# A change to a kernel

A Trainium2 kernel in raw Bass for eight cores. Each change is traced through the code before it is run; then its result is given, and at the end why.

## The inputs

From the reference program:

~~~python
kernel_name = 'mk_prb_d1_jaxref_1024_7db675'
def setup_inputs(seed: int = 0):
    np.random.seed(seed)
    _w = jnp.asarray
    def _L0_attn_setup():
        import jax, jax.numpy as jnp
        import numpy as np
        D_MODEL = 1024
        N_HEADS = 16
        D_LATENT = 256
        HEAD_DIM = D_MODEL // N_HEADS
        def apply_rope(x):
            B, T, H, D = x.shape
            inv_freq = 1.0 / 10000.0 ** (jnp.arange(0, D, 2, dtype=jnp.float32) / D)
            t = jnp.arange(T, dtype=jnp.float32)
            freqs = t[:, None] * inv_freq[None, :]
            sin_f = jnp.sin(freqs)[None, :, None, :]
            cos_f = jnp.cos(freqs)[None, :, None, :]
            x1, x2 = jnp.split(x, 2, axis=-1)
            return jnp.concatenate([x1 * cos_f - x2 * sin_f, x1 * sin_f + x2 * cos_f], axis=-1)
        key = jax.random.key(seed)
        ks = jax.random.split(key, 10)
        B, T = (4, 4096)
        s = lambda fan_in: 1.0 / np.sqrt(fan_in)
        return {'x': jax.random.normal(ks[0], (B, T, D_MODEL), dtype=jnp.float32), 'Wq': jax.random.normal(ks[1], (D_MODEL, D_MODEL), dtype=jnp.float32) * s(D_MODEL), 'bq': jnp.zeros((D_MODEL,), jnp.float32), 'Wdown': jax.random.normal(ks[2], (D_MODEL, D_LATENT), dtype=jnp.float32) * s(D_MODEL), 'bdown': jnp.zeros((D_LATENT,), jnp.float32), 'Wup': jax.random.normal(ks[3], (D_LATENT, 2 * D_MODEL), dtype=jnp.float32) * s(D_LATENT), 'bup': jnp.zeros((2 * D_MODEL,), jnp.float32), 'Wout': jax.random.normal(ks[4], (D_MODEL, D_MODEL), dtype=jnp.float32) * s(D_MODEL), 'bout': jnp.zeros((D_MODEL,), jnp.float32)}
    _L0_attn_in = _L0_attn_setup()
    def _L0_ffn_setup():
        import jax, jax.numpy as jnp
        import numpy as np
        B, S, H, E = (2, 8192, 1024, 8)
        SCALE = 0.5
        key = jax.random.key(seed)
        k1, k2 = jax.random.split(key)
        x = jax.random.normal(k1, (B, S, H), dtype=jnp.float32)
        gate_w = jax.random.normal(k2, (E, H), dtype=jnp.float32) * 0.02
        coeff = SCALE * (1.0 + 0.05 * jnp.arange(E, dtype=jnp.float32))
        expert_w = coeff[:, None, None] * jnp.eye(H, dtype=jnp.float32)
        return {'x': x, 'gate_w': gate_w, 'expert_w': expert_w}
    _L0_ffn_in = _L0_ffn_setup()
    _d = {
        "L0_attn_x": _L0_attn_in["x"],
        "L0_attn_Wq": _L0_attn_in["Wq"],
        "L0_attn_bq": _L0_attn_in["bq"],
        "L0_attn_Wdown": _L0_attn_in["Wdown"],
        "L0_attn_bdown": _L0_attn_in["bdown"],
        "L0_attn_Wup": _L0_attn_in["Wup"],
        "L0_attn_bup": _L0_attn_in["bup"],
        "L0_attn_Wout": _L0_attn_in["Wout"],
        "L0_attn_bout": _L0_attn_in["bout"],
        "L0_ffn_gate_w": _L0_ffn_in["gate_w"],
        "L0_ffn_expert_w": _L0_ffn_in["expert_w"],
    }
    _x0 = _d["L0_attn_x"]
    _d["L0_attn_x"] = jax.random.normal(jax.random.fold_in(jax.random.key(seed), 1), (16, 4096, 1024), dtype=_x0.dtype)
    del _x0
    return _d
~~~

## The kernel

This version passes the check below. Parts that the changes do not touch are left out, as marked.

~~~python
import numpy as np
from contextlib import ExitStack
import concourse.bass as bass
import concourse.mybir as mybir
F32 = mybir.dt.float32
BF16 = mybir.dt.bfloat16
I32 = mybir.dt.int32
U32 = mybir.dt.uint32
AF = mybir.ActivationFunctionType
ALU = mybir.AluOpType
AX = mybir.AxisListType
D = 1024
TT = 256
BIG = float(2**30)
EPS = 1e-5
NOROW = 1000000.0
# ... lines 17 to 24 stand in the diff
        for name in ORDER:
            tile = k - 2 if name[0] == "W" else k
            if name[0] == "P":
# ... lines 28 to 32 left out
def build_core(NT):
    ntok = NT*TT
    NS = NT*2
    NB = NS + 7
    NQ = NT*4
    nc = bass.Bass("TRN2", target_bir_lowering=False)
    dram = lambda name, shape, dt, kind: nc.dram_tensor(name, shape, dt, kind=kind).ap()
# ... lines 40 to 49 left out
    ew_d = dram("ew", [8, D, D], F32, "ExternalInput")
    out_d = dram("out", [ntok, D], F32, "ExternalOutput")
    WeB_d = dram("WeB", [8, D, D], BF16, "Internal")
    WeT_d = dram("WeT", [8, 8, 128, D], BF16, "Internal")
# ... lines 54 to 57 left out
    E = ctx.enter_context
    sb = lambda name, shape, dt: E(nc.sbuf_tensor(name, shape, dt))
    identb = sb("identb", [128, 128], BF16)
    epsc = sb("epsc", [128, 1], F32)
    SC = sb("SC", [128, NS*16], F32)
    XN = [sb(f"XN{h}", [128, D], F32) for h in range(2)]
    HI = [sb(f"HI{h}", [128, D], BF16) for h in range(2)]
    LO = [sb(f"LO{h}", [128, D], BF16) for h in range(2)]
    iotaE = sb("iotaE", [128, 8], F32)
    iotaK = sb("iotaK", [128, NS], F32)
    iotaR = sb("iotaR", [128, 128], F32)
    iotaB = sb("iotaB", [128, NB], F32)
    tokv = sb("tokv", [128, NS], F32)
    itmp = sb("itmp", [128, 128], I32)
    Ltri = sb("Ltri", [128, 128], BF16)
    ones = sb("ones", [128, 128], BF16)
    m8 = sb("m8", [128, NS], F32)
    e8 = sb("e8", [128, NS], F32)
# ... lines 76 to 78 left out
    pos = sb("pos", [128, NS], F32)
    posi = sb("posi", [128, NS], I32)
    pbi = sb("pbi", [128, NS], I32)
    pbf = sb("pbf", [128, NS], F32)
    prf = sb("prf", [128, NS], F32)
    ebw = sb("ebw", [1, 8*NB], F32)
    ebf = sb("ebf", [1, NB], F32)
    ebi = sb("ebi", [1, NB], I32)
    tbl = sb("tbl", [128, NB], F32)
    tbn = sb("tbn", [128, NB], F32)
# ... lines 89 to 108 stand in the diff
    bqc = s1("bqc", [128, 8], F32)
    bkr = s1("bkr", [128, 8], F32)
    bk8 = s1("bk8", [128, 8], F32)
    bdc = s1("bdc", [128, 2], F32)
    BNS = s1("BNS", [128, 24], F32)
    MV = s1("MV", [128, 4], F32)
    RS = s1("RS", [128, 2], F32)
    LV = s1("LV", [128, 2], F32)
    warm = s1("warm", [128, 1], F32)
    NM = s1("NM", [128, 32], F32)
# ... lines 119 to 125 stand in the diff
    GW = Kx[1][0:8, 0:2048].bitcast(F32)
    GWh, GWl = Qx[1][0:8, 0:D], Qx[1][0:8, D:2*D]
    p1.close()
    WeS = [sb(f"WeS{kc}", [128, 8, D], BF16) for kc in range(8)]
    GTr = [sb(f"GTr{r}", [128, D], BF16) for r in range(3)]
    Gr = [HI[0], HI[1], LO[0], LO[1]] + [sb(f"Gr{r}", [128, D], BF16) for r in range(2)]
    Rr = [sb(f"Rr{r}", [128, D], F32) for r in range(NG)]
    ps = lambda name, shape, dt: E(nc.psum_tensor(name, shape, dt))
    SB = [ps(f"SB{r}", [128, 512], F32) for r in range(2)]
    AVB = ps("AVB", [128, 512], F32)
    DB = [ps(f"DB{r}", [128, 512], F32) for r in range(3)]
    PTB = ps("PTB", [128, 1024], BF16)
    TB = ps("TB", [128, 1024], BF16)
    U = unit_numbers(NT)
    sem = lambda name: E(nc.semaphore(name))
    s_c = sem("const_step"); s_id = sem("identity_done"); s_mk = sem("masks_done"); s_const = sem("const_done"); s_mkst = sem("mask_stored")
    s_wq = [sem(f"wq_loaded{j}") for j in range(4)]; s_wdn = sem("wdown_loaded"); s_wuk = sem("wupk_loaded"); s_wuv = sem("wupv_loaded")
    s_wo = sem("wout_loaded"); s_bias = sem("bias_loaded"); s_gf = sem("gate_loaded"); s_brow = sem("bout_rows_loaded"); s_bv = sem("v_bias_rows_loaded")
    s_bk8 = sem("bk8_done"); s_gt = sem("gate_split"); s_gtt = sem("gate_transposed"); s_gte = sem("gate_T_evacuated"); s_x = [sem(f"x_loaded{r}") for r in range(XR)]
    s_bn = sem("bn_done"); s_mv = sem("mean_var_done"); s_lv = sem("ln_var_done"); s_rs = sem("rstd_done"); s_xn = sem("xn_done"); s_xa = sem("x_plus_xn"); s_xs = sem("xsum_done")
    s_hi = sem("hi_done"); s_lo = sem("lo_done")
    s_his = [sem(f"hi_stored{h}") for h in range(2)]
    s_tt = sem("x_transposed"); s_tev = sem("xT_evacuated")
    s_dense = sem("dense_done"); s_df = [sem(f"dense_evacuated{b}") for b in range(3)]
    s_qmv = sem("q_odd_moved"); s_kmv = sem("k_odd_moved"); s_qmk = sem("q_mask_back"); s_kmk = sem("k_mask_back")
    s_vst = [sem(f"v_stored{h}") for h in range(2)]; s_v8 = [sem(f"v8_loaded{h}") for h in range(2)]
    s_smm = sem("scores_done"); s_max = sem("max_done"); s_sub = sem("max_subtracted"); s_exp = sem("exp_done")
    s_sum = sem("p_summed"); s_rd = sem("recip_done"); s_v0 = sem("v_zeros_done")
    s_scl = sem("p_scaled"); s_pt = sem("p_transposed"); s_ptev = sem("pT_evacuated")
    s_av = sem("av_done"); s_avev = sem("av_evacuated")
# ... lines 156 to 162 stand in the diff
    s_sc = [sem(f"rows_scattered{r}") for r in range(NG)]
    s_bt = sem("block_transposed"); s_btev = sem("block_T_evacuated"); s_bm = sem("block_mm"); s_badd = sem("block_added")
    block = E(nc.Block())
    def q_cols(b, grp):
# ... lines 167 to 177 stand in the diff
        g.memset(epsc[:, :], EPS)
        g.memset(Ltri[:, :], 1.0)
        g.iota(itmp[:, 0:128], pattern=[[1, 128]], base=0, channel_multiplier=0).then_inc(s_c, 1)
# ... lines 181 to 185 left out
        g.memset(ones[:, :], 1.0).then_inc(s_c, 1)
# ... lines 187 to 195 left out
        for kc in range(2):
            g.dma_start(WupK[:, kc*D:(kc+1)*D].rearrange("p (h d) -> p h d", d=64),
                        Wup_d.rearrange("(k p) (h u d) -> k p u h d", p=128, u=2, d=64)[kc, :, 0]).then_inc(s_wuk, 16)
        load_wq(2)
        load_wq(3)
        def lo(i, h):
            g.wait_ge(s_hi, 2*i + h + 1)
            if i:
                g.wait_ge(s_tt, 4*(i-1) + h + 3)
            g.tensor_tensor(LO[h][:, :], XN[h][:, :], HI[h][:, :], ALU.subtract).then_inc(s_lo, 1)
        def scale(n):
            g.wait_ge(s_rd, n + 1)
            p3 = Pb[n % 3][:, :].rearrange("p (g x) -> p g x", g=8)
            r3 = R4[:, (n % 4)*8:(n % 4)*8+8].unsqueeze(2).broadcast_to([128, 8, 64])
            g.tensor_tensor(p3, p3, r3, ALU.mult).then_inc(s_scl, 1)
        def x_sum(i, h):
            k = 2*i + h
            xs = X[i % XR][:, h*D:(h+1)*D]
            g.wait_ge(s_xn, k + 1)
            g.tensor_tensor(xs, xs, XN[h][:, :], ALU.add).then_inc(s_xa, 1)
            if k == 0:
# ... lines 217 to 222 stand in the diff
            for par in range(2):
                g.dma_start(WupV[:, kc*D+par*512:kc*D+par*512+512].rearrange("p (c d) -> p c d", d=64),
                            wup[kc, :, 1, par]).then_inc(s_wuv, 16)
# ... lines 226 to 230 left out
        g.dma_start(WoutS[:, :].rearrange("p (k f) -> p k f", k=8),
                    Wout_d.rearrange("(k p) f -> p k f", p=128)).then_inc(s_wo, 16)
        for h in range(2):
            x_sum(0, h)
        g.affine_select(out=Ltri[:, :], in_=Ltri[:, :], compare_op=ALU.is_gt, fill=0.0,
                        base=0, pattern=[[1, 128]], channel_multiplier=-1)
        g.tensor_copy(iotaR[:, :], itmp[:, 0:128])
        g.tensor_copy(iotaB[:, :], itmp[:, 0:NB])
        g.tensor_scalar(iotaK[:, :], itmp[:, 0:NS], 128.0, None, ALU.mult)
        g.tensor_scalar(iotaE[:, :], itmp[:, 0:8], -8.0, None, ALU.add).then_inc(s_c, 1)
        g.wait_ge(s_c, 3)
# ... lines 242 to 262 stand in the diff
                g.wait_ge(s_bt, j - NG + 1)
            g.indirect_dma_start(out=Gr[j % NG][:, :], out_offset=None, in_=xh_d,
                                 in_offset=bass.IndirectOffsetOnAxis(ap=idx[:, j:j+1], axis=0),
                                 bounds_check=bound, oob_is_err=False).then_inc(s_g[j % NG], 16)
        def gather_rows(j):
            if j >= NG:
                g.wait_ge(s_sc[j % NG], 16*(j//NG))
# ... lines 270 to 281 stand in the diff
            if i >= NT - XR:
                g.wait_ge(s_o1[i % XR], 32*(i//XR + 1))
        for j in range(NG - 2):
            gather_rows(j)
        for j in range(NB):
            if j + NG - 1 < NB:
                gather_hi(j + NG - 1)
            if j + NG - 2 < NB:
# ... lines 290 to 294 left out
        for r in range(NG):
            g.wait_ge(s_sc[r], 16*((NB - 1 - r)//NG + 1))
    @block.sync
    def sp(sy):
        def load_x(i):
            if i >= XR:
                sy.wait_ge(s_o1[i % XR], 32*(i//XR))
            sy.dma_start(X[i % XR][:, :].rearrange("p (h f) -> p h f", f=D),
                         x_d[i*TT:(i+1)*TT, :].rearrange("(h p) f -> p h f", p=128)).then_inc(s_x[i % XR], 16)
        def store_rows(i, h):
            u = U["W" + str(2*h + 1), i]
            sy.wait_ge(s_df[u % 3], u//3 + 1)
            u = U["W" + str(2*h), i]
            sy.wait_ge(s_df[u % 3], u//3 + 1)
            sy.dma_start(out_d[i*TT+h*128:i*TT+(h+1)*128, :],
                         X[i % XR][:, h*D:(h+1)*D]).then_inc(s_o1[i % XR], 16)
        def store_hi(i, h):
            sy.wait_ge(s_hi, 2*i + h + 1)
            sy.dma_start(xh_d[i*TT+h*128:i*TT+(h+1)*128, :], HI[h][:, :]).then_inc(s_his[h], 16)
        def transpose_we(m):
            e, c, r = m//8, m % 8, m % 4
            if m % 8 == 0:
                sy.wait_ge(s_web[e], 16)
            if m >= 4:
                sy.wait_ge(s_wst[r], 16*(m//4))
            sy.dma_start(WXS[r][:, :], WeB_d[e][:, c*128:(c+1)*128], transpose=True).then_inc(s_wx[r], 16)
        def store_we(m):
# ... lines 322 to 327 stand in the diff
        load_x(1)
        bv = bup_d.rearrange("(c o u d) -> u o c d", o=2, u=2, d=64)
        for par in range(2):
            sy.dma_start(bvB[:, par*512:par*512+512].rearrange("p (c d) -> p c d", d=64),
# ... lines 332 to 338 left out
        for r in range(2):
            sy.dma_start(Qx[r][64:68, 2048:4096], mk_d[0]).then_inc(s_mkst, 16)
            sy.dma_start(Kx[r][64:68, 2048:4096], mk_d[1]).then_inc(s_mkst, 16)
        done_x = 0
        for k in range(NT + 2):
# ... lines 344 to 350 stand in the diff
                    transpose_we(m)
# ... lines 352 to 362 stand in the diff
                for m in range(4*(k-3), 4*(k-3)+4):
                    transpose_we(m)
                    done_x = m + 1
            if k + 2 < NT:
                load_x(k + 2)
            if i < NT:
                b = i % 2
                for j in range(4):
                    u = U["Q" + str(j), i]
                    sy.wait_ge(s_df[u % 3], u//3 + 1)
# ... lines 373 to 378 stand in the diff
                    u = U["K" + str(j), i]
                    sy.wait_ge(s_df[u % 3], u//3 + 1)
                sy.dma_start(Kx[b][0:64, 2048:4096], Kx[b][64:128, 0:2048]).then_inc(s_kmv, 16)
                for h in range(2):
                    for j in range(2):
                        u = U["V" + str(2*h + j), i]
# ... lines 385 to 387 left out
                    sy.dma_start(v_d[b, h*128:(h+1)*128, :], VST[h][:, :]).then_inc(s_vst[h], 16)
                    if h == 0:
                        sy.wait_ge(s_kmv, 16*(i+1))
                        sy.dma_start(Kx[b][64:68, 0:2048], mk_d[1]).then_inc(s_kmk, 16)
                        if k + 1 < NT:
                            store_hi(k + 1, 1)
                    sy.wait_ge(s_vst[h], 16*(i+1))
                    if i >= 2:
                        sy.wait_ge(s_av, 4*(i-1))
                    for o in range(2):
# ... lines 398 to 411 stand in the diff
            if u >= 3:
                t.wait_ge(s_df[u % 3], u//3)
            return DB[u % 3]
        def transposes(i, j):
            h, low = TORD[j]//2, TORD[j] % 2
            if low:
# ... lines 418 to 422 left out
            src = LO[h] if low else HI[h]
            for c in range(8):
                last = t.transpose(TB[:, c*128:(c+1)*128], src[:, c*128:(c+1)*128], identb[:, :])
            last.then_inc(s_tt, 1)
        def q_unit(i, j):
            db = bank(U["Q" + str(j), i])
            if i == 0:
                t.wait_ge(s_wq[j], 16)
            for c in (2*j, 2*j + 1):
                for kc in range(8):
                    last = t.matmul(db[:, (c % 2)*TT:(c % 2)*TT+TT], WqS[:, kc*D+c*128:kc*D+(c+1)*128],
                                    xnT[i % 2][:, kc*TT:(kc+1)*TT], start=(kc == 0), stop=(kc == 7))
            last.then_inc(s_dense, 1)
        def lat_unit(i):
            db = bank(U["lat", i])
# ... lines 438 to 440 left out
            for c in range(2):
                for kc in range(8):
                    last = t.matmul(db[:, c*TT:(c+1)*TT], WdownS[:, kc*256+c*128:kc*256+(c+1)*128],
                                    xnT[i % 2][:, kc*TT:(kc+1)*TT], start=(kc == 0), stop=(kc == 7))
            last.then_inc(s_dense, 1)
        def gate_unit(i):
            db = bank(U["gate", i])
# ... lines 448 to 450 left out
            for h in range(2):
                for src, low in ((xnT[i % 2], 0), (loT, 1)):
                    for kc in range(8):
                        last = t.matmul(db[:, h*16:(h+1)*16], src[:, kc*TT+h*128:kc*TT+(h+1)*128],
                                        GT[:, kc*16:(kc+1)*16], start=(low == 0 and kc == 0), stop=(low == 1 and kc == 7))
            last.then_inc(s_dense, 1)
        def k_unit(i, j):
            db = bank(U["K" + str(j), i])
# ... lines 459 to 462 left out
            for c in (2*j, 2*j + 1):
                for kc in range(2):
                    last = t.matmul(db[:, (c % 2)*TT:(c % 2)*TT+TT], WupK[:, kc*D+c*128:kc*D+(c+1)*128],
                                    latT[:, kc*TT:(kc+1)*TT], start=(kc == 0), stop=(kc == 1))
            last.then_inc(s_dense, 1)
        def v_unit(i, j):
            db = bank(U["V" + str(j), i])
# ... lines 470 to 472 left out
            for kc in range(2):
                last = t.matmul(db[:, :], latT[:, kc*TT+h*128:kc*TT+(h+1)*128],
                                WupV[:, kc*D+par*512:kc*D+par*512+512], start=(kc == 0), stop=(kc == 1))
            last.then_inc(s_dense, 1)
        def w_unit(i, j):
            db = bank(U["W" + str(j), i])
# ... lines 479 to 482 left out
            for c in range(8):
                last = t.matmul(db[:, :], OST[i % 2][:, c*TT+h*128:c*TT+(h+1)*128],
                                WoutS[:, c*D+half*512:c*D+half*512+512], start=(c == 0), stop=(c == 7))
            last.then_inc(s_dense, 1)
        def scores(n):
# ... lines 488 to 495 left out
            for blk in range(4):
                for o in range(2):
                    for a2 in range(2):
                        grp = q*16 + blk*4 + a2*2 + o
                        last = t.matmul(SB[n % 2][a2*64:a2*64+64, blk*128+o*64:blk*128+o*64+64],
                                        q_cols(i % 2, grp), k_cols(i % 2, grp), start=True, stop=True)
            last.then_inc(s_smm, 1)
        def p_transposes(n):
            t.wait_ge(s_scl, n + 1)
# ... lines 505 to 508 left out
            for gg in range(4):
                last = t.transpose(PTB[:, gg*128:(gg+1)*128], Pb[n % 3][:, gg*128:(gg+1)*128], identb[:, :])
            last.then_inc(s_pt, 1)
        def av(n):
# ... lines 513 to 520 left out
            for blk in range(4):
                for a2 in range(2):
                    grp = q*8 + blk*2 + a2
                    for o in range(2):
                        v8 = V8[i % 2][o][:, grp*64:grp*64+64]
                        cols = blk*128 + a2*64 + o*32
                        for par in range(2):
                            last = t.matmul(AVB[par*64:par*64+64, cols:cols+32], v8,
# ... lines 529 to 539 stand in the diff
        t.wait_ge(s_gt, 2)
        for kc in range(8):
            for low, src in ((0, GWh), (1, GWl)):
                last = t.transpose(PTB[:, kc*16+low*8:kc*16+low*8+8], src[:, kc*128:(kc+1)*128], identb[0:8, 0:8])
        last.then_inc(s_gtt, 1)
        for k in range(NT + 2):
            p, w, nxt = k < NT, 0 <= k - 2 < NT, k + 1 < NT
            for s in range(8):
                n = 4*(k-1) + s//2
                if s % 2 == 0 and 0 <= n < NQ:
                    scores(n)
                if p and s == 0:
                    lat_unit(k)
                if p and s == 1:
                    q_unit(k, 1)
# ... lines 555 to 560 stand in the diff
                    v_unit(k, 1)
                if w and s == 4:
                    w_unit(k - 2, 0)
# ... lines 564 to 571 left out
                if s % 2 == 0 and 0 <= n - 1 < NQ:
                    p_transposes(n - 1)
                if s % 2 == 1 and 0 <= n - 1 < NQ:
# ... lines 575 to 583 left out
                    k_unit(k, 3)
                    v_unit(k, 0)
                if p and s == 5:
# ... lines 587 to 601 stand in the diff
            t.wait_ge(s_g[j % NG], 16*(j//NG + 1))
            if j >= 2:
                t.wait_ge(s_btev, j - 1)
            for c in range(8):
                last = t.transpose(TBS[j % 2][:, c*128:(c+1)*128], Gr[j % NG][:, c*128:(c+1)*128], identb[:, :])
            last.then_inc(s_bt, 1)
        t.wait_ge(s_idx, 1)
        t.wait_ge(s_ebi, 1)
        for u in (len(U) - 1, len(U) - 2, len(U) - 3):
# ... lines 611 to 618 left out
        for j in range(NB):
            reg = r_next
            e = t.snap(reg, donate=True, min_val=0, max_val=7)
            if j + 1 < NB:
                r_next = block_expert(j + 1)
            if j + 2 < NB:
                block_transposes(j + 2)
            if j < 8:
                t.wait_ge(s_we[j], 128)
# ... lines 628 to 631 left out
            for half in range(2):
                for kc in range(8):
                    w = WeS[kc][:, bass.ds(e, 1), half*512:half*512+512]
                    last = t.matmul(SETS[j % 3][half][:, :], GTr[j % 3][:, kc*128:(kc+1)*128], w,
                                    start=(kc == 0), stop=(kc == 7))
                    held.add(last.concise().split("R[")[1].split("]")[0])
                last.then_inc(s_bm, 1)
# ... lines 639 to 643 left out
    def act(a):
# ... lines 645 to 649 left out
        def rstd(i, h):
# ... lines 651 to 655 left out
            a.activation(RS[:, h:h+1], LV[:, h:h+1], AF.Exp, scale=-0.5).then_inc(s_rs, 1)
        def hi(i, h):
            a.wait_ge(s_xn, 2*i + h + 1)
            if i:
                a.wait_ge(s_tt, 4*(i-1) + h + 1)
                a.wait_ge(s_his[h], 16*i)
                a.wait_ge(s_lo, 2*(i-1) + h + 1)
            a.copy(HI[h][:, :], XN[h][:, :]).then_inc(s_hi, 1)
        def t_evac(i, j):
            h, low = TORD[j]//2, TORD[j] % 2
            a.wait_ge(s_tt, 4*i + j + 1)
            dst = loT if low else xnT[i % 2]
            a.copy(dst[:, :].rearrange("p (c x) -> p c x", x=TT)[:, :, h*128:(h+1)*128],
                   TB[:, :].rearrange("p (c x) -> p c x", x=128)).then_inc(s_tev, 1)
        def lat_evac(i):
            u = U["lat", i]
            a.wait_ge(s_dense, u + 1)
            if i == 0:
                a.wait_ge(s_bias, 64)
            for c in range(2):
                last = a.activation(latT[:, c*TT:(c+1)*TT], DB[u % 3][:, c*TT:(c+1)*TT], AF.Identity,
                                    bias=bdc[:, c:c+1])
            last.then_inc(s_df[u % 3], 1)
        def gate_evac(i):
            u = U["gate", i]
            a.wait_ge(s_dense, u + 1)
            a.copy(SC[:, 32*i:32*i+32], DB[u % 3][:, 0:32]).then_inc(s_df[u % 3], 1)
        def k_evac(i, j):
            u = U["K" + str(j), i]
            a.wait_ge(s_dense, u + 1)
            if i >= 2 and j == 0:
                a.wait_ge(s_smm, 4*(i-1))
# ... lines 688 to 690 left out
            for c in (2*j, 2*j + 1):
                last = a.activation(Kx[i % 2][:, c*TT:(c+1)*TT].rearrange("p (t g) -> p t g", t=4),
                                    DB[u % 3][:, (c % 2)*TT:(c % 2)*TT+TT].rearrange("p (g t) -> p t g", t=4),
                                    AF.Identity, bias=bk8[:, c:c+1], scale=0.125)
            last.then_inc(s_df[u % 3], 1)
        def av_evac(n):
            i, q = n//4, n % 4
            a.wait_ge(s_av, n + 1)
            if q == 0 and i >= 2:
                a.wait_ge(s_dense, U["W3", i-2] + 1)
# ... lines 701 to 708 left out
        def pt_evac(n):
            a.wait_ge(s_pt, n + 1)
            if n >= 2:
                a.wait_ge(s_av, n - 1)
# ... lines 713 to 723 left out
        for k in range(NT + 2):
            p = k < NT
            for s in range(8):
# ... lines 727 to 731 left out
                if s % 2 == 0 and 0 <= n < NQ:
# ... lines 733 to 735 left out
                if s % 2 == 0 and 0 <= n - 1 < NQ:
                    pt_evac(n - 1)
                if s % 2 == 1 and 0 <= n - 1 < NQ:
# ... lines 739 to 747 left out
                if k + 1 < NT and s in (2, 4):
                    hi(k + 1, s//2 - 1)
                if k + 1 < NT and s >= 4:
# ... lines 751 to 757 stand in the diff
                a.wait_ge(s_bm, 2*(j-2))
            a.copy(GTr[j % 3][:, :], TBS[j % 2][:, :]).then_inc(s_btev, 1)
    @block.vector
    def dve(v):
        def ln_stats(i, h):
            k = 2*i + h
            if h == 0:
                v.wait_ge(s_x[i % XR], 16*(i//XR + 1))
            xs = X[i % XR][:, h*D:(h+1)*D]
# ... lines 767 to 770 left out
        def ln_norm(i, h):
            k = 2*i + h
            xs = X[i % XR][:, h*D:(h+1)*D]
            v.wait_ge(s_rs, k + 1)
            if i:
                v.wait_ge(s_xa, 2*(i-1) + h + 1)
                v.wait_ge(s_hi, 2*(i-1) + h + 1)
                v.wait_ge(s_lo, 2*(i-1) + h + 1)
            v.tensor_scalar(XN[h][:, :], xs, MV[:, 2*h:2*h+1], RS[:, h:h+1],
                            ALU.subtract, ALU.mult).then_inc(s_xn, 1)
        def q_evac(i, j):
            u = U["Q" + str(j), i]
            v.wait_ge(s_dense, u + 1)
            if i >= 2 and j == 0:
                v.wait_ge(s_smm, 4*(i-1))
# ... lines 786 to 788 left out
            v.tensor_tensor(dst, src, bias, ALU.add).then_inc(s_df[u % 3], 1)
        def w_evac(i, j):
            u = U["W" + str(j), i]
            h, half = j//2, j % 2
            v.wait_ge(s_dense, u + 1)
            xs = X[i % XR][:, h*D+half*512:h*D+half*512+512]
            if j == 0:
                v.wait_ge(s_xs, 2*i + 2)
            v.tensor_tensor(xs, DB[u % 3][:, :], xs, ALU.add).then_inc(s_df[u % 3], 1)
        def row_max(n):
            v.wait_ge(s_smm, n + 1)
# ... lines 800 to 803 left out
            v.tensor_tensor(s3, s3, nm.unsqueeze(2).broadcast_to([128, 8, 64]), ALU.add).then_inc(s_sub, 1)
        def p_sum(n):
            v.wait_ge(s_exp, n + 1)
            if n >= 4:
                v.wait_ge(s_scl, n - 3)
            su = SU[:, (n % 4)*8:(n % 4)*8+8]
            v.tensor_reduce(su, Pb[n % 3][:, :].rearrange("p (g x) -> p g x", g=8), AX.X, ALU.add).then_inc(s_sum, 1)
            v.wait_ge(s_sum, n + 1)
            v.reciprocal(R4[:, (n % 4)*8:(n % 4)*8+8], su).then_inc(s_rd, 1)
        def v_evac(i, j):
            u = U["V" + str(j), i]
            h, par = j//2, j % 2
            v.wait_ge(s_dense, u + 1)
            if i and par == 0:
                v.wait_ge(s_vst[h], 16*i)
            if i == 0 and j == 0:
                v.wait_ge(s_bv, 32)
            v.tensor_tensor(VST[h][:, par*512:par*512+512], DB[u % 3][:, :], bvB[:, par*512:par*512+512],
                            ALU.add).then_inc(s_df[u % 3], 1)
        fA, fB = XN[0][:, 0:8*NS], XN[0][:, 512:512+8*NS]
        fC, fD = XN[1][:, 0:8*NS], XN[1][:, 512:512+8*NS]
        OH = HI[0][:, 0:8*NS]
        step = [0]
        def done(inst):
            inst.then_inc(s_so, 1)
            step[0] += 1
            v.wait_ge(s_so, step[0])
        def choose():
            u = U["gate", NT - 1]
# ... lines 833 to 838 stand in the diff
            se = lambda f: f.rearrange("p (s e) -> p s e", e=8)
            sc3 = SC[:, :].rearrange("p (s x) -> p s x", x=16)
            iE = iotaE[:, :].unsqueeze(1).broadcast_to([128, NS, 8])
            done(v.tensor_tensor(se(fA), sc3[:, :, 0:8], sc3[:, :, 8:16], ALU.add))
            done(v.tensor_reduce(m8[:, :], se(fA), AX.X, ALU.max))
            done(v.tensor_tensor(se(fB), se(fA), m8[:, :].unsqueeze(2).broadcast_to([128, NS, 8]), ALU.is_equal))
            done(v.tensor_tensor(se(fB), se(fB), iE, ALU.mult))
# ... lines 846 to 870 stand in the diff
            done(v.tensor_reduce(nb[:, :], es(b), AX.X, ALU.add))
            done(v.tensor_scalar(nb[:, :], nb[:, :], 1.0, None, ALU.max))
            done(v.tensor_copy(pfx[0][:, :], nb[:, :]))
            for r, k in enumerate((1, 2, 4)):
                src, dst = pfx[r % 2], pfx[(r + 1) % 2]
                v.tensor_copy(dst[:, 0:k], src[:, 0:k])
# ... lines 877 to 882 stand in the diff
            done(v.tensor_tensor(se(fB), se(fB), se(OH), ALU.mult))
            done(v.tensor_reduce(pos[:, :], se(fB), AX.X, ALU.add))
            done(v.tensor_copy(posi[:, :], pos[:, :]))
            done(v.tensor_scalar(pbi[:, :], posi[:, :], 7, None, ALU.logical_shift_right))
            done(v.tensor_copy(pbf[:, :], pbi[:, :]))
            done(v.scalar_tensor_tensor(prf[:, :], pbf[:, :], -128.0, pos[:, :], ALU.mult, ALU.add))
            eb3 = ebw[:, :].rearrange("p (j e) -> p j e", e=8)
            done(v.tensor_tensor(eb3, iotaB[0:1, :].unsqueeze(2).broadcast_to([1, NB, 8]),
# ... lines 891 to 909 stand in the diff
                v.memset(Gr[r][:, :], 0.0)
            v.memset(Gr[3][:, :], 0.0).then_inc(s_z, 1)
        for r in range(2):
            v.memset(V8[r][0][64:128, :], 0.0)
            last = v.memset(V8[r][1][0:64, :], 0.0)
        last.then_inc(s_v0, 1)
# ... lines 916 to 924 left out
        v.tensor_scalar(bk8[:, :], bkr[:, :], 0.125, None, ALU.mult).then_inc(s_bk8, 1)
        for k in range(NT + 2):
            p, w = k < NT, 0 <= k - 2 < NT
            for s in range(8):
                n = 4*(k-1) + s//2
                if s % 2 == 0 and 0 <= n < NQ:
                    row_max(n)
                if p and s < 4:
                    q_evac(k, s)
                if p and s in (4, 6):
                    v_evac(k, s - 3)
                if k + 1 < NT and s in (2, 4):
                    ln_norm(k + 1, s//2 - 1)
                if w and s in (5, 7):
                    w_evac(k - 2, s - 5)
                if s % 2 == 0 and 0 <= n < NQ:
                    p_sum(n)
                if p and s in (3, 5):
                    v_evac(k, s - 3)
                if k + 1 < NT and s in (1, 3):
# ... lines 945 to 959 stand in the diff
        for j in range(NB):
            v.wait_ge(s_r[j % NG], 16*(j//NG + 1))
            for half in range(2):
                v.wait_ge(s_bm, 2*j + half + 1)
                rs = Rr[j % NG][:, half*512:half*512+512]
                v.tensor_tensor(rs, SETS[j % 3][half][:, :], rs, ALU.add).then_inc(s_badd, 1)
# ... lines 966 to 998 left out
~~~

## The check

Each version is built for the chip and then run in the instruction-level simulator with its race detector on. The run must end, and the outputs must be finite and agree with the reference within bounds. A version can fail by a data race, a semaphore race, a deadlock, NaN or inf, wrong values, a read of memory that it has not written, or a refusal by the build. The simulator fills memory that was never written with NaN and refuses most reads of bytes that still belong to an earlier tile.

## Change 1, to the kernel above

~~~diff
--- before.py
+++ after.py
@@ -17,8 +17,8 @@
 XR = 5
 NG = 6
 TORD = (0, 2, 1, 3)
-ORDER = ("lat", "gate", "Q0", "Q1", "K0", "K1", "Q2", "K2", "Q3", "K3", "V0", "V1", "W0", "W1", "V2", "V3",
-         "W2", "W3", "PSP", "PST")
+ORDER = ("lat", "gate", "Q0", "Q1", "K0", "K1", "Q2", "K2", "PSP", "PST", "Q3", "K3", "V0", "V1", "W0", "W1",
+         "V2", "V3", "W2", "W3")
 def unit_numbers(NT):
     number = {}
     for k in range(NT + 2):
@@ -89,20 +89,27 @@
     idx = sb("idx", [128, NB], U32)
     p1 = ExitStack()
     s1 = lambda name, shape, dt: p1.enter_context(nc.sbuf_tensor(name, shape, dt))
+    xnT, Qx, Kx, V8 = [None]*2, [None]*2, [None]*2, [None]*2
+    LA, LB = (NT - 2) % 2, (NT - 1) % 2
+    WXS = [p1.enter_context(nc.sbuf_tensor(f"WXS{r}", [128, D], BF16, is_transpose_dest=True)) for r in range(4)]
+    loT = s1("loT", [128, 8*TT], BF16)
+    xnT[LA] = s1(f"xnT{LA}", [128, 8*TT], BF16)
     WqS = s1("WqS", [128, 8*D], BF16)
+    xnT[LB] = s1(f"xnT{LB}", [128, 8*TT], BF16)
     WdownS = s1("WdownS", [128, 8*256], BF16)
     WupK = s1("WupK", [128, 2*D], BF16)
     WupV = s1("WupV", [128, 2*D], BF16)
-    xnT = [s1(f"xnT{r}", [128, 8*TT], BF16) for r in range(2)]
-    loT = s1("loT", [128, 8*TT], BF16)
-    WXS = [p1.enter_context(nc.sbuf_tensor(f"WXS{r}", [128, D], BF16, is_transpose_dest=True)) for r in range(4)]
+    Qx[LA] = s1(f"Qx{LA}", [128, 4096], BF16)
+    Kx[LA] = s1(f"Kx{LA}", [128, 4096], BF16)
+    V8[LA] = [s1(f"V8{b}{LA}", [128, 32*64], BF16) for b in range(2)]
+    VST = [s1(f"VST{h}", [128, D], BF16) for h in range(2)]
+    bvB = s1("bvB", [128, D], F32)
+    Qx[LB] = s1(f"Qx{LB}", [128, 4096], BF16)
+    Kx[LB] = s1(f"Kx{LB}", [128, 4096], BF16)
+    WoutS = s1("WoutS", [128, 8*D], BF16)
+    V8[LB] = [s1(f"V8{b}{LB}", [128, 32*64], BF16) for b in range(2)]
+    OST = [s1(f"OST{r}", [128, 8*TT], BF16) for r in range(2)]
     latT = s1("latT", [128, 2*TT], BF16)
-    VST = [s1(f"VST{h}", [128, D], BF16) for h in range(2)]
-    Qx = [s1(f"Qx{r}", [128, 4096], BF16) for r in range(2)]
-    Kx = [s1(f"Kx{r}", [128, 4096], BF16) for r in range(2)]
-    V8 = [[s1(f"V8{b}{r}", [128, 32*64], BF16) for b in range(2)] for r in range(2)]
-    WoutS = s1("WoutS", [128, 8*D], BF16)
-    OST = [s1(f"OST{r}", [128, 8*TT], BF16) for r in range(2)]
     Pb = [s1(f"P{r}", [128, 512], BF16) for r in range(3)]
     PT = [s1(f"PT{r}", [128, 512], BF16) for r in range(2)]
     GT = s1("GT", [128, 128], BF16)
@@ -119,7 +126,6 @@
     SU = s1("SU", [128, 32], F32)
     R4 = s1("R4", [128, 32], F32)
     mkQ, mkK = OST[0][0:4, :], OST[1][0:4, :]
-    bvB = s1("bvB", [128, D], F32)
     boB = s1("boB", [128, D], F32)
     XO = {r: s1(f"X{r}", [128, 2*D], F32) for r in (2, 3, 4, 0, 1)}
     X = [XO[r] for r in range(XR)]
@@ -156,7 +162,7 @@
     s_o1 = [sem(f"rows_stored{r}") for r in range(XR)]
     s_web = [sem(f"we_cast{e}") for e in range(8)]; s_wx = [sem(f"we_transposed{r}") for r in range(4)]
     s_wst = [sem(f"we_stored{r}") for r in range(4)]
-    s_so = sem("sort_step"); s_oh = sem("onehot_done"); s_hot = sem("slot_onehots"); s_tbm = sem("table_mm")
+    s_so = sem("sort_step"); s_oh = sem("onehot_done"); s_hot = sem("numbers_of_slots"); s_rk = sem("rank_onehots"); s_he = sem("block_onehots"); s_tbm = sem("table_mm")
     s_idx = sem("table_done"); s_ebi = sem("block_experts_done"); s_z = sem("gather_rows_zeroed")
     s_we = [sem(f"we_loaded{e}") for e in range(8)]
     s_g = [sem(f"hi_gathered{r}") for r in range(NG)]; s_r = [sem(f"rows_gathered{r}") for r in range(NG)]
@@ -167,11 +173,12 @@
         return Qx[b][0:68, :].rearrange("p (x g) -> p g x", g=64)[:, grp]
     def k_cols(b, grp):
         return Kx[b][0:68, :].rearrange("p (o c t g) -> p g t o c", o=2, c=8, t=4)[:, grp]
-    HR = [HI[1][:, r*256:(r+1)*256].bitcast(F32) for r in range(4)]
-    HB = [(LO[0] if r < 2 else LO[1])[:, (r % 2)*2*NB:(r % 2 + 1)*2*NB].bitcast(F32) for r in range(4)]
-    def hot_slices(slot):
-        per = NS//8
-        return (max(0, slot - 1)*per, slot*per) if 1 <= slot <= 8 else (0, 0)
+    HR = [HI[1], LO[0]]
+    HB = [XN[r][:, :].bitcast(BF16)[:, 0:16*NB] for r in range(2)]
+    HE = [XN[r][:, :].bitcast(BF16)[:, 16*NB:24*NB] for r in range(2)]
+    NBAT = NS//8
+    def hot_batches(k, slot):
+        return range((slot - 1)*NBAT//4, slot*NBAT//4) if k == NT and 1 <= slot <= 4 else ()
     @block.gpsimd
     def pool(g):
         g.memset(identb[:, :], 0.0)
@@ -217,6 +224,8 @@
                 g.wait_ge(s_brow, 16)
             g.wait_ge(s_xa, k + 1)
             g.tensor_tensor(xs, xs, boB[:, :], ALU.add).then_inc(s_xs, 1)
+        def cast_we(e):
+            g.dma_start(WeB_d[e], ew_d[e]).then_inc(s_web[e], 16)
         lo(0, 0)
         lo(0, 1)
         for kc in range(2):
@@ -242,21 +251,6 @@
         g.iota(itmp[:, 0:NS], pattern=[[128, NS]], base=1, channel_multiplier=1).then_inc(s_c, 1)
         g.wait_ge(s_c, 4)
         g.tensor_copy(tokv[:, :], itmp[:, 0:NS]).then_inc(s_const, 1)
-        for k in range(NT + 2):
-            if 1 <= k <= 16 and k % 2 == 1 and k//2 < 8:
-                g.dma_start(WeB_d[k//2], ew_d[k//2]).then_inc(s_web[k//2], 16)
-            for s in range(8):
-                n = 4*(k-1) + s//2
-                if s % 2 == 0 and 0 <= n < NQ:
-                    scale(n)
-                if s == 0 and 1 <= k < NT:
-                    x_sum(k, 1)
-                if s == 6 and k + 1 < NT:
-                    x_sum(k + 1, 0)
-                if k + 1 < NT and s in (3, 5):
-                    lo(k + 1, (s - 3)//2)
-        for e in range((NT + 2)//2 if NT < 16 else 8, 8):
-            g.dma_start(WeB_d[e], ew_d[e]).then_inc(s_web[e], 16)
         bound = g.to_reg(ntok - 1)
         def gather_hi(j):
             if j >= NG:
@@ -270,12 +264,40 @@
             g.indirect_dma_start(out=Rr[j % NG][:, :], out_offset=None, in_=out_d,
                                  in_offset=bass.IndirectOffsetOnAxis(ap=idx[:, j:j+1], axis=0),
                                  bounds_check=bound, oob_is_err=False).then_inc(s_r[j % NG], 16)
-        g.wait_ge(s_idx, 1)
-        for h in range(2):
-            g.wait_ge(s_his[h], 16*NT)
-        g.wait_ge(s_z, 1)
-        for j in range(4):
-            gather_hi(j)
+        def first_gathers():
+            g.wait_ge(s_idx, 1)
+            for h in range(2):
+                g.wait_ge(s_his[h], 16*NT)
+            g.wait_ge(s_z, 1)
+            for j in range(4):
+                gather_hi(j)
+        def numbers(b):
+            g.wait_ge(s_he, b + 1)
+            he = HE[b % 2].rearrange("p (s j) -> p s j", s=8)
+            hb = HB[b % 2].rearrange("p (u s j) -> p u s j", u=2, s=8)
+            g.tensor_tensor(hb[:, 0], he, tokv[:, 0:1].unsqueeze(2).broadcast_to([128, 8, NB]), ALU.mult)
+            g.tensor_tensor(hb[:, 1], he, iotaR[:, b*8:b*8+8].unsqueeze(2).broadcast_to([128, 8, NB]),
+                            ALU.mult).then_inc(s_hot, 1)
+        for k in range(NT + 2):
+            if k % 2 == 1 and k <= min(15, NT - 3):
+                cast_we(k//2)
+            if k == NT - 2:
+                for e in range((min(15, NT - 3) + 1)//2, 8):
+                    cast_we(e)
+            for s in range(8):
+                n = 4*(k-1) + s//2
+                if s % 2 == 0 and 0 <= n < NQ:
+                    scale(n)
+                if s == 0 and 1 <= k < NT:
+                    x_sum(k, 1)
+                if s == 6 and k + 1 < NT:
+                    x_sum(k + 1, 0)
+                if k + 1 < NT and s in (3, 5):
+                    lo(k + 1, (s - 3)//2)
+                for b in hot_batches(k, s):
+                    numbers(b)
+                if k == NT and s == 7:
+                    first_gathers()
         g.wait_ge(s_z, 2)
         gather_hi(4)
         for i in range(NT):
@@ -322,6 +344,10 @@
             e, c, r = m//8, m % 8, m % 4
             sy.wait_ge(s_wx[r], 16*(m//4 + 1))
             sy.dma_start(WeT_d[e, c], WXS[r][:, :]).then_inc(s_wst[r], 16)
+        def load_we(kc, end=0):
+            for e in range(8):
+                for c in range(kc, max(end, kc + 1)):
+                    sy.dma_start(WeS[c][:, e], WeT_d[e, c]).then_inc(s_we[e], 16)
         load_x(0)
         sy.dma_start(GW, gw_d).then_inc(s_gf, 16)
         sy.dma_start(boB[:, :], bout_d.partition_broadcast(128)).then_inc(s_brow, 16)
@@ -344,7 +370,7 @@
             i = k
             if k >= 3:
                 store_rows(k - 3, 1)
-            if k == NT:
+            if k == NT - 1:
                 for m in range(max(0, done_x - 4), done_x):
                     store_we(m)
                 for m in range(done_x, 64):
@@ -352,11 +378,14 @@
                     store_we(m)
                 for r in range(4):
                     sy.wait_ge(s_wst[r], 16*16)
-                sy.wait_ge(s_dense, U["V3", NT-1] + 1)
-                for e in range(8):
-                    for kc in range(3):
-                        sy.dma_start(WeS[kc][:, e], WeT_d[e, kc]).then_inc(s_we[e], 16)
-            if 3 <= k < 19 and k < NT:
+                sy.wait_ge(s_dense, U["gate", NT-1] + 1)
+                load_we(0)
+            if k == NT:
+                sy.wait_ge(s_av, NQ - 4)
+                for h in range(2):
+                    sy.wait_ge(s_vst[h], 16*NT)
+                load_we(4)
+            if 3 <= k < 19 and k < NT - 1:
                 for m in range(4*(k-3), 4*(k-3)+4):
                     if m >= 4:
                         store_we(m - 4)
@@ -373,6 +402,9 @@
                 sy.dma_start(Qx[b][0:64, 2048:4096], Qx[b][64:128, 0:2048]).then_inc(s_qmv, 16)
                 if k + 1 < NT:
                     store_hi(k + 1, 0)
+                else:
+                    sy.wait_ge(s_dense, U["Q3", i] + 1)
+                    load_we(1)
                 sy.wait_ge(s_qmv, 16*(i+1))
                 sy.dma_start(Qx[b][64:68, 0:2048], mk_d[0]).then_inc(s_qmk, 16)
                 for j in range(4):
@@ -398,14 +430,20 @@
                         sy.dma_start(V8[b][o][o*64:o*64+64, h*1024:(h+1)*1024].rearrange("p (g d) -> p g d", d=64),
                                      v_d[b, h*128:(h+1)*128, :].rearrange(
                                          "(g o t) (q d) -> o (t q) g d", o=2, t=4, d=64)[o]).then_inc(s_v8[h], 16)
+            if k == NT - 1:
+                sy.wait_ge(s_dense, U["V3", k] + 1)
+                load_we(2)
+                sy.wait_ge(s_smm, NQ - 4)
+                load_we(3)
             if k >= 2 and k - 2 < NT:
                 store_rows(k - 2, 0)
+            if k == NT:
+                sy.wait_ge(s_smm, NQ)
+                load_we(5)
         store_rows(NT - 1, 1)
         sy.wait_ge(s_dense, len(U))
         sy.wait_ge(s_av, NQ)
-        for e in range(8):
-            for kc in range(3, 8):
-                sy.dma_start(WeS[kc][:, e], WeT_d[e, kc]).then_inc(s_we[e], 16)
+        load_we(6, 8)
     @block.tensor
     def pe(t):
         def bank(u):
@@ -529,11 +567,15 @@
                                             PT[n % 2][:, blk*128+a2*64+par*32:blk*128+a2*64+par*32+32],
                                             start=True, stop=True)
             last.then_inc(s_av, 1)
-        def table_mm(slot):
-            for s in range(*hot_slices(slot)):
-                t.wait_ge(s_hot, s + 1)
-                t.matmul(TB[:, 0:2*NB].bitcast(F32), HR[s % 4], HB[s % 4],
-                         start=(s == 0), stop=(s == NS - 1)).then_inc(s_tbm, 1)
+        def table_mm(b):
+            t.wait_ge(s_hot, b + 1)
+            t.wait_ge(s_rk, b + 1)
+            hb = HB[b % 2].rearrange("p (u s j) -> p s u j", u=2, s=8)
+            for s in range(8):
+                last = t.matmul(TB[:, 0:4*NB].bitcast(F32).rearrange("p (u j) -> p u j", u=2),
+                                HR[b % 2][:, s*128:s*128+128], hb[:, s],
+                                start=(b == 0 and s == 0), stop=(b == NBAT - 1 and s == 7))
+            last.then_inc(s_tbm, 1)
         t.wait_ge(s_id, 1)
         for j in range(4):
             transposes(0, j)
@@ -555,6 +597,13 @@
                 if p and s == 2:
                     k_unit(k, 1)
                     q_unit(k, 2)
+                if k == NT - 1 and s == 3:
+                    t.wait_ge(s_const, 1)
+                    t.wait_ge(s_oh, 1)
+                    db = bank(U["PSP"])
+                    t.matmul(db[:, 0:8*NS], Ltri[:, :], HI[0][:, 0:8*NS], start=True, stop=True).then_inc(s_dense, 1)
+                    db = bank(U["PST"])
+                    t.matmul(db[:, 0:8*NS], ones[:, :], HI[0][:, 0:8*NS], start=True, stop=True).then_inc(s_dense, 1)
                 if p and s == 3:
                     q_unit(k, 3)
                 if p and s == 4:
@@ -587,15 +636,8 @@
                     v_unit(k, 2)
                 if nxt and s >= 4:
                     transposes(k + 1, s - 4)
-                if k >= NT:
-                    table_mm(8*(k - NT) + s - 1)
-                if k == NT - 1 and s == 7:
-                    t.wait_ge(s_const, 1)
-                    t.wait_ge(s_oh, 1)
-                    db = bank(U["PSP"])
-                    t.matmul(db[:, 0:8*NS], Ltri[:, :], HI[0][:, 0:8*NS], start=True, stop=True).then_inc(s_dense, 1)
-                    db = bank(U["PST"])
-                    t.matmul(db[:, 0:8*NS], ones[:, :], HI[0][:, 0:8*NS], start=True, stop=True).then_inc(s_dense, 1)
+                for b in hot_batches(k, s - 1):
+                    table_mm(b)
         SETS = [(DB[0], DB[1]), (DB[2], AVB), (SB[0], SB[1])]
         TBS = [TB, PTB]
         def block_transposes(j):
@@ -751,7 +793,6 @@
                     t_evac(k + 1, s - 4)
         TBS = [TB, PTB]
         a.wait_ge(s_dense, len(U))
-        a.wait_ge(s_o1[2], 32*((NT - 1 - 2)//XR + 1))
         for j in range(NB):
             a.wait_ge(s_bt, j + 1)
             if j >= 3:
@@ -833,6 +874,7 @@
             v.wait_ge(s_df[u % 3], u//3 + 1)
             v.wait_ge(s_hi, 2*NT)
             v.wait_ge(s_lo, 2*NT)
+            v.wait_ge(s_xa, 2*NT)
             v.wait_ge(s_tt, 4*NT)
             for h in range(2):
                 v.wait_ge(s_his[h], 16*NT)
@@ -846,25 +888,28 @@
             done(v.tensor_reduce(e8[:, :], se(fB), AX.X, ALU.min))
             v.tensor_tensor(se(OH), e8[:, :].unsqueeze(2).broadcast_to([128, NS, 8]), iE,
                             ALU.is_equal).then_inc(s_oh, 1)
-        def slots():
+        es = lambda f: f.rearrange("p (e s) -> p e s", e=8)
+        se = lambda f: f.rearrange("p (s e) -> p s e", e=8)
+        steps = (1, 2, 4, 8, 16, 32)[:NS.bit_length() - 1]
+        total = (fC, fD)[len(steps) % 2]
+        spare = (fD, fC)[len(steps) % 2]
+        def counts():
             u = U["PSP"]
             v.wait_ge(s_dense, u + 2)
             v.tensor_copy(fA, DB[u % 3][:, 0:8*NS]).then_inc(s_df[u % 3], 1)
             u = U["PST"]
-            es = lambda f: f.rearrange("p (e s) -> p e s", e=8)
-            se = lambda f: f.rearrange("p (s e) -> p s e", e=8)
             sev = lambda f: f.rearrange("p (s e) -> p e s", e=8)
             v.tensor_copy(es(fC), sev(DB[u % 3][:, 0:8*NS]))
             last = v.tensor_copy(es(fB), sev(DB[u % 3][:, 0:8*NS]))
             last.then_inc(s_df[u % 3], 1)
             v.wait_ge(s_df[u % 3], u//3 + 1)
             a, b = fC, fD
-            k = 1
-            while k < NS:
+            for k in steps:
                 v.tensor_copy(es(b)[:, :, 0:k], es(a)[:, :, 0:k])
                 done(v.tensor_tensor(es(b)[:, :, k:NS], es(a)[:, :, k:NS], es(a)[:, :, 0:NS-k], ALU.add))
                 a, b = b, a
-                k *= 2
+        def bases():
+            a, b = total, spare
             tot = es(a)[:, :, NS-1:NS]
             done(v.tensor_tensor(es(b), tot.broadcast_to([128, 8, NS]),
                                  iotaK[:, :].unsqueeze(1).broadcast_to([128, 8, NS]), ALU.is_gt))
@@ -877,6 +922,8 @@
                 done(v.tensor_tensor(dst[:, k:8], src[:, k:8], src[:, 0:8-k], ALU.add))
             done(v.tensor_tensor(pfx[0][:, :], pfx[1][:, :], nb[:, :], ALU.subtract))
             done(v.tensor_scalar(base[:, :], pfx[0][:, :], 128.0, None, ALU.mult))
+        def slots():
+            a = total
             done(v.tensor_tensor(es(a), es(a), es(fB), ALU.subtract))
             done(v.tensor_tensor(se(fB), se(fA), es(a).rearrange("p e s -> p s e"), ALU.add))
             done(v.tensor_tensor(se(fB), se(fB), base[:, :].unsqueeze(1).broadcast_to([128, NS, 8]), ALU.add))
@@ -891,19 +938,21 @@
                                  pfx[0][0:1, :].unsqueeze(1).broadcast_to([1, NB, 8]), ALU.is_ge))
             done(v.tensor_reduce(ebf[:, :], eb3, AX.X, ALU.add))
             v.tensor_scalar(ebi[:, :], ebf[:, :], -1.0, None, ALU.add).then_inc(s_ebi, 1)
-        def slot_onehots(slot):
-            for s in range(*hot_slices(slot)):
-                if s >= 4:
-                    v.wait_ge(s_tbm, s - 3)
-                if s == 0:
-                    v.wait_ge(s_const, 1)
-                v.tensor_scalar(HR[s % 4], iotaR[:, :], prf[:, s:s+1], None, ALU.is_equal)
-                v.tensor_scalar(HB[s % 4], iotaB[:, :], pbf[:, s:s+1], tokv[:, s:s+1],
-                                ALU.is_equal, ALU.mult).then_inc(s_hot, 1)
+        def onehots(b):
+            if b >= 2:
+                v.wait_ge(s_tbm, b - 1)
+            v.tensor_tensor(HE[b % 2].rearrange("p (s j) -> p s j", s=8),
+                            iotaB[:, :].unsqueeze(1).broadcast_to([128, 8, NB]),
+                            pbf[:, b*8:b*8+8].unsqueeze(2).broadcast_to([128, 8, NB]), ALU.is_equal).then_inc(s_he, 1)
+            v.tensor_tensor(HR[b % 2][:, :].rearrange("p (s r) -> p s r", s=8),
+                            iotaR[:, :].unsqueeze(1).broadcast_to([128, 8, 128]),
+                            prf[:, b*8:b*8+8].unsqueeze(2).broadcast_to([128, 8, 128]), ALU.is_equal).then_inc(s_rk, 1)
         def table():
-            v.wait_ge(s_tbm, NS)
-            done(v.tensor_scalar(tbn[:, :], TB[:, 0:2*NB].bitcast(F32), 0.0, NOROW, ALU.is_equal, ALU.mult))
-            done(v.scalar_tensor_tensor(tbl[:, :], TB[:, 0:2*NB].bitcast(F32), -1.0, tbn[:, :], ALU.add, ALU.add))
+            v.wait_ge(s_tbm, NBAT)
+            low, high = TB[:, 0:2*NB].bitcast(F32), TB[:, 2*NB:4*NB].bitcast(F32)
+            done(v.tensor_scalar(tbn[:, :], low, 0.0, NOROW, ALU.is_equal, ALU.mult))
+            done(v.scalar_tensor_tensor(tbl[:, :], low, -1.0, tbn[:, :], ALU.add, ALU.add))
+            done(v.scalar_tensor_tensor(tbl[:, :], high, 128.0, tbl[:, :], ALU.mult, ALU.add))
             done(v.tensor_scalar(tbl[:, :], tbl[:, :], 0.0, None, ALU.max))
             v.tensor_copy(idx[:, :], tbl[:, :]).then_inc(s_idx, 1)
             for r in range(3):
@@ -945,15 +994,20 @@
                     ln_stats(k + 1, s//2)
                 if w and s in (5, 7):
                     w_evac(k - 2, s - 4)
-                if k == NT - 1 and s == 4:
+                if k == NT - 1 and s == 1:
                     choose()
-                if k == NT and s == 0:
+                if k == NT - 1 and s == 3:
+                    counts()
+                if k == NT - 1 and s == 5:
+                    bases()
+                if k == NT - 1 and s == 7:
                     slots()
-                if k >= NT:
-                    slot_onehots(8*(k - NT) + s)
-                if k == NT + 1 and s == 2:
+                for b in hot_batches(k, s):
+                    onehots(b)
+                if k == NT and s == 5:
                     table()
-        v.wait_ge(s_o1[2], 32*((NT - 1 - 2)//XR + 1))
+        v.wait_ge(s_scl, NQ)
+        v.wait_ge(s_xs, 2*NT)
         v.memset(Gr[4][:, :], 0.0)
         v.memset(Gr[5][:, :], 0.0).then_inc(s_z, 1)
         SETS = [(DB[0], DB[1]), (DB[2], AVB), (SB[0], SB[1])]
~~~

### Trace

1. Diff by hunk.
 - ORDER: PSP and PST move from the end to between K2 and Q3, which shifts unit numbers, `DB` banks, and `s_dense`/`s_df` values.
 - p1 allocation: reordered so that WeS0..7 lie over known buffers. bvB moves.
 - Semaphores: `s_rk` and `s_he` are new, and `s_hot` is renamed.
 - HR, HB, HE: now in HI[1], LO[0] and XN. `hot_slices` becomes `hot_batches`.
 - Pool: `cast_we`, `first_gathers`, `numbers`, with a moved loop.
 - SP: `load_we` is split into early pieces, and the transposes are drained at k = NT-1.
 - PE: `table_mm` runs per batch. The PSP/PST matmuls move from k = NT-1, s = 7 to s = 3.
 - ACT: one `s_o1[2]` wait is removed.
 - DVE: `choose` gains an `s_xa` wait and moves to s = 1. `slots` splits into `counts` (s = 3), `bases` (s = 5) and `slots` (s = 7). `onehots` is new, and `table` is changed. The tail waits on `s_scl` and `s_xs`.

2. Sizes. The x batch has 16·4096 rows. Over eight cores that gives 8192 tokens, so NT = 32, NS = 64, NB = 71, NQ = 128, NBAT = 8. LA = 0 and LB = 1.

3. New layout in KiB per partition, from the p1 base: WXS 0-8, loT 8-12, xnT0 12-16, WqS 16-32, xnT1 32-36, Wdown/WupK/WupV 36-48, Qx0/Kx0 48-64, V8[0] 64-72, VST 72-76, bvB 76-80, Qx1/Kx1 80-96, WoutS 96-112, V8[1] 112-120, OST 120-128. Each WeS is 8·1024·2 = 16 KiB, so WeS0 covers WXS, loT and xnT0, and WeS1 covers WqS. The p1 sum is unchanged because buffers only move.

4. Is `load_we(0)` at k = 31 early? It waits for `s_wst[r]` = 256 on all four rings and for `s_dense >= U["gate", 31] + 1`. The last read of loT is that gate unit, and xnT0 belongs to tile 30, whose units precede it on PE. The Trainium skill says matmuls start and complete in program order, so the wait covers the reads. `load_we(1)` waits for Q3 of tile 31, the last reader of WqS. Both close.

5. Do the casts reach all eight experts? `k % 2 == 1 and k <= min(15, 29)` gives k = 1, 3, ..., 15, hence e = 0..7, and the k = 30 loop is range(8, 8), which is empty. SP transposes at k = 3..18 give m = 0..63, so at k = 31 only stores 60..63 remain.

6. Does `choose` at k = 31, s = 1 stall? `s_xa` = 64 needs x_sum(31, 1), on Pool at k = 31, s = 0, which follows scale(120). That needs p_sum(120), on DVE at s = 0. `s_tt` = 128 comes from PE at k = 30, and the hi stores are issued in SP's k = 30 pass. The gate evacuation's ACT slot is not printed. However, K0 reuses the gate's bank (gate+3), and K0 is issued before scores(121) because K1 and Q2 stand after the scores at s = 2. So ACT must evacuate the gate before exp(121), or the passing kernel would already have stuck. `choose` completes and `s_oh` rises.

7. Unit numbers at k = 31. Let PSP be u. Then K1 = u-3, Q2 = u-2, K2 = u-1, PST = u+1, Q3 = u+2, K3 = u+3, V0 = u+4. The lines that number the "P" names (28 to 32) are not printed. The emission at k = NT-1 between K2 and Q3 agrees with the new list, and `bank` is consistent with it.

8. PE at k = 31, s = 3. It waits for `s_oh`, and `bank(U["PSP"])` needs K1 evacuated (ACT). PST needs Q2 evacuated, which is q_evac(31, 2) on DVE at s = 2. Then Q3 needs K2 evacuated (ACT). All three can run, and `s_dense` reaches u+3.

9. PE's next units are `k_unit(k, 3)` followed by `v_unit(k, 0)`; the printed order is K3 first. `db = bank(U["K" + str(j), i])` for u+3 executes `t.wait_ge(s_df[u % 3], u//3)` with its argument u+3. The value is (u+3)//3 = u//3 + 1 on PSP's bank, so PSP's own evacuation must have counted. Each unit adds exactly one to its `s_df`, so nothing else can supply that increment.

10. Who evacuates PSP? Only `counts()`: `v.tensor_copy(fA, DB[u % 3][:, 0:8*NS]).then_inc(s_df[u % 3], 1)`. It is on DVE, under `if k == NT - 1 and s == 3`, near the end of the slot body. Is anything before it in that slot dependent on K3 or V0?

11. DVE at k = 31, s = 3, in order.
 - `q_evac(k, s)` for s < 4 gives q_evac(31, 3), which waits for `s_dense >= u+3` and is satisfied by Q3.
 - The (4, 6), (2, 4) and (5, 7) branches are skipped, and row_max/p_sum need even s.
 - `if p and s in (3, 5): v_evac(k, s - 3)` gives v_evac(31, 0), with `v.wait_ge(s_dense, u + 1)` for V0, that is `s_dense >= u+5`.
 - ln_stats is skipped since k+1 = 32.
 - Only then comes `counts()`.

12. The cycle: DVE's v_evac(31, 0) waits for V0 on PE. V0 stands behind K3 on PE. K3 waits for PSP's evacuation. That evacuation is in `counts()`, behind v_evac(31, 0) on DVE. `s_dense` stays at u+3 while u+5 is required. V0 would also need PST's bank (u+1 is three before u+4), which `counts()` evacuates too, so there is a second edge in the same direction.

13. Could another engine break it? ACT performs lat, gate and K evacuations and never touches PSP or PST. Pool cannot access PSUM. The removed version had PSP after W3 at s = 7 with `slots` at k = 32, s = 0, so no unit that DVE awaited came in between. In the new one, the passes k = 0..30 have no P units and run normally, so the stop appears only at k = 31.

14. Remaining places, briefly. HB takes columns 0:1136 and HE 1136:1704 of the 2048 bf16 columns of XN[r]. The table uses 4·71 = 284 bf16 columns of TB. HE, HB and HR reuse waits for `s_tbm >= b - 1`, which covers batch b-2. `numbers` uses iotaR columns b·8..b·8+7 as s values up to 63 and token bases from tokv column 0, so low + 128·s matches. None of these is reached before the stop.

15. Weighing. The early loads before k = 31, s = 3 are ordered by their waits, and no illegal operand shows in the printed lines. The PE-DVE cycle is independent of timing and data. The forecast is that the kernel will stop for ever in the last tile, with PE at K3 and DVE at v_evac(31, 0).

Verdict before the run: it deadlocks (chance of passing: 3 in 100).

### Result

The version deadlocked.

~~~text
DeadlockException: Deadlock detected!
simulate(): machine quiescent with 5 timeline(s) still parked — deadlock:
  Core 0: PE waits for ACT, ACT waits for PE.
  Core 0: PE is stuck at I-17424 (EventSemaphore, just before kernel.py:503): dense_evacuated0 (Sem140) is 186 and must be >= 187. ACT I-25404 (Activation, kernel.py:734) would add 1, but comes 2 instructions after I-25402, where ACT is stuck; 6 more instructions would add to it.
  Core 0: ACT is stuck at I-25402 (EventSemaphore, just before kernel.py:734): dense_done (Sem139) is 561 and must be >= 562. PE I-17429 (Matmult, kernel.py:503) would add 1, but comes 5 instructions after I-17424, where PE is stuck; 16 more instructions would add to it.
  Core 0: DVE is stuck at I-28255 (EventSemaphore, just before kernel.py:862): dense_done (Sem139) is 561 and must be >= 563. PE I-17429 (Matmult, kernel.py:503) would add 1, but comes 5 instructions after I-17424, where PE is stuck; 16 more instructions would add to it.
  Core 0: SP is stuck at I-2840 (EventSemaphore, just before kernel.py:413): dense_evacuated0 (Sem140) is 186 and must be >= 188. DVE I-28259 (TensorCopy, kernel.py:899) would add 1, but comes 4 instructions after I-28255, where DVE is stuck; 6 more instructions would add to it.
  Core 0: PL is stuck at I-785 (EventSemaphore, just before kernel.py:217): recip_done (Sem156) is 122 and must be >= 123. DVE I-28291 (Reciprocal, kernel.py:853) would add 1, but comes 36 instructions after I-28255, where DVE is stuck; 5 more instructions would add to it.
~~~

## Trying a fix

Step 12 found this. PSP is unit 558, so K3 is 561: PE wants dense_evacuated0 at 561//3 = 187, which PSP's copy in `counts()` supplies. DVE waits in `v_evac(31, 0)` for dense_done 563 with 561 reached. `counts()` has to run before that evacuation and after `q_evac(31, 3)`.

~~~diff
--- before.py
+++ after.py
@@ -989,4 +989,6 @@
                 if s % 2 == 0 and 0 <= n < NQ:
                     p_sum(n)
+                if k == NT - 1 and s == 3:
+                    counts()
                 if p and s in (3, 5):
                     v_evac(k, s - 3)
@@ -997,6 +999,4 @@
                 if k == NT - 1 and s == 1:
                     choose()
-                if k == NT - 1 and s == 3:
-                    counts()
                 if k == NT - 1 and s == 5:
                     bases()
~~~

`q_evac(31, 3)` already waits for dense_done 561, which covers PSP and PST, so `counts()` adds no wait on another engine's later work. Its copies free the banks of K3 and V0, and `v_evac(31, 0)` can then finish. No buffer or count changes. The risk lies in what the stop hid: the `load_we` pieces from `load_we(2)` on, the batches shared by DVE, Pool and PE, and the table sums. Their printed waits appear to close, so a pass is more likely than not. Chance of passing: 77 in 100.

The patched version passed the check.

The run confirms that `counts()` ahead of `v_evac(31, 0)` removes the cycle, and that nothing it hid fails the check; the patched version was not run on a chip. The patch cures the fault and keeps the whole change. The order asked for before the run was stricter than needed on one side: `counts()` waits only for dense_done 560, which needs Q2's evacuation in slot 2 and not Q3's, so only its place before `v_evac(31, 0)` is required and it could also stand ahead of `q_evac(31, 3)`. Issuing PSP and PST behind V0, in `ORDER` and on PE, is another place, not tried.

## Why change 1 failed

The deciding rule comes from the code: `bank` waits for the evacuation of the unit three earlier, and an engine executes its stream in order. Before the change, the place of PSP and PST behind W3 protected these lines. A chip would hang as well: the Trainium skill's "Debugging Trainium Hangs" lists unsatisfiable semaphore waits as a cause, and its PSUM page makes the VectorE queue strict FIFO.

The trace in hindsight. Steps 11 and 12 decided it, and they reached the real cause. The message's headline pairs PE with ACT, but its ACT line waits for K3 itself, so ACT only follows. This agrees with step 13, by which ACT never evacuates PSP or PST.

Step 6 rested partly on unprinted lines, namely where K0 is issued and ACT's slots. The result settles its conclusion: DVE stands past `choose()` in slot 3. Step 7 assumed the numbering of the "P" names, which the message bears out, and with it NT = 32 from step 2. The accesses checked in steps 4, 5 and 14 named no second fault, and the patched version keeps them and passes.

To carry over. When units that share a ring of PSUM banks are moved earlier in one engine's stream, check on the evacuating engine that the new evacuations stand before any wait for a unit that reuses those banks or is issued behind one that does.
